# A change to a kernel

A Trainium2 kernel in raw Bass. Each change is traced through the code before it is run; then its result is given, and at the end why.

## The inputs

From the reference program:

~~~python
kernel_name = 'mk_vit_tower_d2_tok_img256_r4_9a2f83'
~~~

The reference program's inputs, by name, type and shape:

~~~text
x: float32 [4, 64, 128, 64]
L0_tok_W: float32 [64, 1152]
L0_attn_wq: float32 [1024, 64]
L0_attn_wkv: float32 [128, 64]
L0_attn_wo: float32 [64, 1024]
L0_attn_q_norm_w: float32 [64]
L0_attn_k_norm_w: float32 [64]
L0_ffn_router_w: float32 [8, 64]
L0_ffn_w1: float32 [8, 64, 64]
L0_ffn_b1: float32 [8, 64]
L0_ffn_w2: float32 [8, 64, 64]
L0_ffn_b2: float32 [8, 64]
L1_attn_Wq: float32 [64, 64]
L1_attn_bq: float32 [64]
L1_attn_Wk: float32 [64, 64]
L1_attn_bk: float32 [64]
L1_attn_Wv: float32 [64, 64]
L1_attn_bv: float32 [64]
L1_attn_Wl: float32 [64, 64]
L1_attn_bl: float32 [64]
L1_attn_gamma: float32 [64]
L1_attn_beta: float32 [64]
L1_ffn_gate_w: float32 [64, 8]
L1_ffn_gate_b: float32 [8]
L1_ffn_w1: float32 [8, 64, 256]
L1_ffn_b1: float32 [8, 256]
L1_ffn_w2: float32 [8, 256, 64]
L1_ffn_b2: float32 [8, 64]
~~~

## The kernel

This version passes the check below. Parts that the changes do not touch are left out, as marked.

~~~python
from contextlib import ExitStack
import numpy as np
import concourse.bass as bass
from concourse import mybir
F32 = mybir.dt.float32
BF16 = mybir.dt.bfloat16
I32 = mybir.dt.int32
U32 = mybir.dt.uint32
ALU = mybir.AluOpType
ACT = mybir.ActivationFunctionType
X = mybir.AxisListType.X
P = 128
IMAGES, CH, T, V = 4, 64, 128, 64
D = 64
PATCH, STRIDE = 16, 8
NPATCH = T // STRIDE
SEQ = V * NPATCH
TILES = SEQ // P
ALLT = IMAGES * TILES
FREQ = PATCH // 2 + 1
HEADS = 16
PAIRS = HEADS // 2
WINDOW = 128
CHUNK = 32
CHUNKS = SEQ // CHUNK
SPAN = WINDOW + CHUNK
EARLY = WINDOW // CHUNK
NQ = 4
# ... lines 29 to 39 left out
HALF = 512
Q_COLS, K_COLS, MOE_COLS, Q1_COLS = 0, 2 * PAIRS * P, 2 * (PAIRS + 1) * P, 2 * (PAIRS + 1) * P + E * D
# ... lines 42 to 49 left out
class Chain:
    def __init__(self, engine, sem):
        self.engine, self.sem, self.n = engine, sem, 0
    def step(self, ins):
        self.n += 1
        ins.then_inc(self.sem, 1)
        self.engine.wait_ge(self.sem, self.n)
def program(nc, inp, out, sent_rows, answered_rows):
    with ExitStack() as ctx:
        def sb(name, shape, dt=F32):
            return ctx.enter_context(nc.sbuf_tensor(name, shape, dt))
        def sem(name):
            return ctx.enter_context(nc.semaphore(name))
        ps = ctx.enter_context(nc.psum_tensor("ps", [P, 8, HALF], F32))
        bank = [ps[:, i, :] for i in range(8)]
        shapes = {k: (list(v.shape), v.dtype) for k, v in inp.items()}
        loaded = ["ident", "dft", "rope_cos", "rope_sin", "lower", "first_weight",
# ... lines 67 to 72 stand in the diff
            "p (o c) -> p o c", c=CH)
        sbuf["moe_w2"] = big2[:, 0, P:P + E // 2 * D].rearrange("p (k d) -> p k d", d=D)
        moe_b2_rows = big2[:, 0, P + E // 2 * D:P + E // 2 * D + E * D]
        proj_w = sbuf["proj_w"]
        moe_w2 = sb("moe_w2", [P, E // 2, P])
        row_of_t_rows = big2[:, 0, 0:P]
        window_mask_rows = big2[:, 1, 0:(EARLY + 1) * SPAN].rearrange("p (v k) -> p v k", k=SPAN)
        row_of_t = sb("row_of_t", [P, P], BF16)
        window_mask = sb("window_mask", [P, EARLY + 1, SPAN], BF16)
        ident, lower = sbuf["ident"], sbuf["lower"]
        qn, kn, wqk = sb("qn", [P, 1]), sb("kn", [P, 1]), sb("wqk", [P, 1])
        bq, bk = sb("bq", [P, 1]), sb("bk", [P, 1])
        bvcol, bvrep = sb("bvcol", [D, 1]), sb("bvrep", [D, P])
        blrow, gammarow, betarow = sb("blrow", [P, D]), sb("gammarow", [P, D]), sb("betarow", [P, D])
        vbias = sb("vbias", [P, D])
        gate_b = sb("gate_b", [P, E])
        both_halves = sb("both_halves", [P, D])
        part_rows = sb("part_rows", [P, P], BF16)
        moe_b2 = sb("moe_b2", [P, E * D], BF16)
# ... lines 92 to 116 left out
        xT = sb("xT", [P, HALF])
        qT = big1[:].rearrange("p a n -> p (a n)").rearrange("p (c a t) -> p c a t", a=PAIRS, t=CHUNK)
        sq = big2[:].rearrange("p a n -> p (a n)").rearrange("p (c a t) -> p c a t", a=PAIRS, t=CHUNK)
        oT = big2
        work = sb("work", [P, 4 * HALF])
        prod = xflat[:, 3 * SEQ:7 * SEQ].rearrange("p (a c n) -> p a c n", a=2, c=2)
        probs = work[:, 0:3 * NQ * SPAN].rearrange("p (a q k) -> p a q k", a=3, q=NQ)
        rq = sb("rq", [P, CHUNKS, 2, 2])
        rqflat = rq[:].rearrange("p c a e -> p (c a e)")
        kT = sb("kT", [P, WINDOW + SEQ])
        rk = sb("rk", [P, TILES])
        vwin = sb("vwin", [P, CHUNKS, D])
        xn = vwin[:, 0:TILES, :].rearrange("p (j w) d -> p j w d", w=2)
        xn_in_order = vwin[:, 0:TILES, :].rearrange("p (j w) d -> p w j d", w=2)
        vrem = sb("vrem", [P, CHUNKS, D])
        tmp, moe = vrem[:, 0:TILES, :], vrem[:, TILES:2 * TILES, :]
        turned = sb("turned", [P, 2 * HALF])
        pT = sb("pT", [P, 2, (NQ + 1) * P])
# ... lines 135 to 137 left out
        tokensT = work[:, 2 * HALF:3 * HALF]
# ... lines 139 to 142 left out
        sums_turned = pTr_own[:].rearrange("p a n -> p (a n)")
        newton = pTr_own
        small = sb("small", [P, 4, 4, NQ])
        lg = sb("lg", [P, 8, TILES, E])
        comb = sb("comb", [P, TILES, E])
        hT = big2[:].rearrange("p a b -> p (a b)")
        res = sb("res", [P, ALLT, D])
# ... lines 150 to 156 stand in the diff
            "v_dve", "kprod", "scores_done", "bias_ready", "exp_done", "scaled", "transposed",
            "pT_ready", "pTr_ready", "pv_done", "oT_ready", "wo_done", "sums_inverted",
# ... lines 159 to 169 stand in the diff
            return ap.unsqueeze(1).to_broadcast([ap.shape[0], n, ap.shape[1]])
        def layernorm(v, ch, src, dst, diff, work, stat, tiles):
            ch.step(v.tensor_reduce(stat[:, 0, :tiles], src, X, ALU.add))
            ch.step(v.tensor_scalar(stat[:, 1, :tiles], stat[:, 0, :tiles], 1.0 / D, None, ALU.mult))
            ch.step(v.tensor_tensor(diff, src, bc(stat[:, 1, :tiles], D), ALU.subtract))
            ch.step(v.tensor_tensor(work, diff, diff, ALU.mult))
            ch.step(v.tensor_reduce(stat[:, 2, :tiles], work, X, ALU.add))
            ch.step(v.tensor_scalar(stat[:, 3, :tiles], stat[:, 2, :tiles], 1.0 / D, LN_EPS, ALU.mult, ALU.add))
            one_over_root(v, ch, stat[:, 4, :tiles], stat[:, 3, :tiles])
            v.tensor_tensor(dst, diff.rearrange("p (w j) d -> p w j d", w=2),
                            bc(stat[:, 4, :tiles], D).rearrange("p (w j) d -> p w j d", w=2),
                            ALU.mult).then_inc(S["xn_ready"], 1)
        def one_over_root(v, ch, dst, x):
            n = x.shape[1]
            half, y, t = (newton[:, k, 0:n] for k in range(3))
            ch.step(v.tensor_scalar(half.bitcast(I32), x.bitcast(I32), 1, None, ALU.logical_shift_right))
            ch.step(v.tensor_scalar(y.bitcast(I32), half.bitcast(I32), -1.0, float(0x5F3759DF), ALU.mult, ALU.add))
            for k in range(3):
                ch.step(v.tensor_tensor(t, y, y, ALU.mult))
                ch.step(v.scalar_tensor_tensor(out=t, in0=t, scalar=-0.5, in1=x, op0=ALU.mult, op1=ALU.mult))
                ch.step(v.scalar_tensor_tensor(out=dst if k == 2 else y, in0=t, scalar=1.5, in1=y, op0=ALU.add,
# ... lines 191 to 205 left out
        def both_banks(first):
            return ps[:, first:first + 2, :].rearrange("p a n -> p (a n)")
        def turn_normed(pe, at):
            pe.wait_ge(S["xn_ready"], 1)
            for j in range(TILES // 2):
                ins = nc.tensor.transpose(bank[at + j // 2][:, P * (j % 2):P * (j % 2) + P], xn[:, j].rearrange("p w d -> p (w d)"), ident[:])
                if j % 2:
                    ins.then_inc(S["xT_psum"], 1)
        def turned_scalar(a, at):
            a.wait_ge(S["xT_psum"], 1)
            nc.scalar.activation(xT[:, 0:HALF // 2], bank[at][:, 0:HALF // 2], ACT.Copy)
        def turned_vector(v, at):
            v.wait_ge(S["xT_psum"], 2)
            v.tensor_copy(xT[:, HALF // 2:], bank[at + 1][:, 0:HALF // 2])
# ... lines 220 to 251 stand in the diff
                ch.step(v.memset(part_rows[:], 0.0))
                for row in (0, 32, 64):
                    v.memset(part_rows[row:row + 1, :], 1.0)
                v.memset(ones[:], 1.0)
                v.memset(ones_mean[:], 1.0 / (ALLT * P))
                v.memset(zeros[:], 0.0)
                v.memset(base[:], 0.0)
                v.memset(kT[:], 0.0)
# ... lines 260 to 266 stand in the diff
                split_bias(v, ch, moe_b2_rows, moe_b2, room[:, 0:E * D // 2].bitcast(BF16),
                           room[:, E * D:E * D + E * D // 2].bitcast(BF16), room[:, 2 * E * D:3 * E * D])
                v.tensor_tensor(both_halves[:], ident[:, 0:D], ident[:, D:P], ALU.add)
                for half in range(2):
                    r = slice(D * half, D * half + CHUNK)
                    v.tensor_copy(row_of_t[r], row_of_t_rows[r])
                    v.tensor_copy(window_mask[r], window_mask_rows[r])
                v.tensor_scalar(bq[:], bq[:], 1.0 / D, None, ALU.mult)
                ch.step(v.tensor_scalar(wqk[:], qn[:], kn[:, 0:1], float(np.sqrt(D)), ALU.mult, ALU.mult))
                ch.step(v.tensor_scalar(bvrep[:], zeros[0:D, :], bvcol[:, 0:1], None, ALU.add))
                v.sem_inc(S["h_ready"], 1)
# ... lines 278 to 280 left out
                v.tensor_tensor(vbias[:], bank[1][:, 0:D], blrow[:], ALU.add)
                ch.step(v.tensor_copy(wvl[:], bank[1][:, D:2 * D]))
            @block.tensor
            def _(pe):
                pe.wait_ge(S["tok_loaded"], 32)
                w = sbuf["tok_w"]
                for o in range(D):
                    for j in range(2):
                        ins = nc.tensor.matmul(bank[0][D * j:D * j + D, o * STRIDE:(o + 1) * STRIDE], w[:, o, :],
                                               sbuf["dft"][:, j * STRIDE:(j + 1) * STRIDE], start=True, stop=True)
                ins.then_inc(S["tok_done"], 1)
                pe.wait_ge(S["h_ready"], 1)
                nc.tensor.matmul(bank[1][:, 0:D], bvrep[:], sbuf["wl1"][:], start=True, stop=True)
                for r in range(2):
                    ins = nc.tensor.matmul(bank[1][half_rows(r), D:2 * D], sbuf["wvT1"][:], sbuf["wl1"][:], start=True,
# ... lines 296 to 306 stand in the diff
            sp.dma_start(xb[:], inp["x"][bass.ds(b, 1)].rearrange("b p r s -> (b p) r s")).then_inc(s, 16)
        def token_products(r):
            for w in range(2):
                ins = nc.tensor.matmul(bank[5][D * w:D * w + D, :], weff[:, r, :], xb[:, r, w * HALF:(w + 1) * HALF],
                                       start=(r == 0), stop=(r == STRIDE - 1))
            return ins
        def turn_halves(done):
            for j in range(TILES // 2):
                ins = nc.tensor.transpose(bank[3][:, P * j:P * j + P], tokensT[:, P * j:P * j + P], ident[:])
            ins.then_inc(done, 1)
        def tokens(block):
# ... lines 318 to 322 left out
            def _(a):
                a.wait_ge(S["tok_done"], 1)
                nc.scalar.activation(h[:].rearrange("p (w j) d -> p j w d", w=2),
                                     bank[3][:].rearrange("p (j w d) -> p j w d", w=2, d=D), ACT.Copy).then_inc(S["h_ready"], 1)
# ... lines 327 to 333 left out
        PAIR_ORDER = (PAIRS, *range(PAIRS))
# ... lines 335 to 337 left out
        ROPE = (sbuf["rope_cos"], sbuf["rope_sin"])
        def project(block):
            @block.tensor
            def _(pe):
                def k_sums():
                    pe.wait_ge(S["square_done"], 1)
                    for i in range(TILES):
                        ins = nc.tensor.matmul(bank[7][:, i:i + 1], k_squares[:, P * i:P * i + P],
                                               sbuf["by_head"][:, 0:1], start=True, stop=True)
                    ins.then_inc(S["v_psum"], 1)
                def token_values():
                    pe.wait_ge(S["v_dve"], 1)
                    for j in range(TILES // 2):
                        for w in range(2):
                            ins = nc.tensor.matmul(bank[6 + w][:, D * j:D * j + D], xT[half_rows(w), P * j:P * j + P],
                                                   sbuf["wv0"][half_rows(w), :], start=True, stop=True)
                    ins.then_inc(S["v_psum"], 1)
                def k_norms():
                    pe.wait_ge(S["v_act"], 1)
                    pe.wait_ge(S["k_root"], 1)
                    for w in range(2):
                        ins = nc.tensor.matmul(bank[6 + w][:], ones[:], diag[:, w * HALF:(w + 1) * HALF], start=True,
                                               stop=True)
                    ins.then_inc(S["v_psum"], 1)
                def q_sums(hh):
                    pe.wait_ge(S["square_done"], 5 + 4 * hh)
                    if hh == 0:
                        pe.wait_ge(S["v_dve"], 2)
                    else:
                        pe.wait_ge(S["q_root"], 2 * hh)
                    for w in range(2):
                        for a in range(4):
                            ins = nc.tensor.matmul(bank[6 + w][32 * a:32 * a + 32, :], sbuf["by_head"][:],
# ... lines 371 to 376 stand in the diff
                        if s >= 3:
                            pe.wait_ge(S["prod_done"], s - 2)
                            pe.wait_ge(S["square_done"], (s - 3) // 2 + 1)
                        first = (2 * PAIR_ORDER[u] + c) * P
                        both_products(2 * (s % 3), slice(first, first + P)).then_inc(S["proj_done"], 1)
                    if s == K_SUMS:
# ... lines 383 to 390 left out
            def _(a):
                for u, pair in enumerate(PAIR_ORDER):
                    a.wait_ge(S["prod_done"], 2 * u + 1)
                    src = both_banks(2 * (2 * u % 3))
                    if pair < PAIRS:
                        nc.scalar.activation(sq[:, :, pair, :], src.rearrange("p (c t) -> p c t", t=CHUNK),
                                             ACT.Square).then_inc(S["square_done"], 1)
                    else:
                        nc.scalar.activation(k_squares, src, ACT.Square).then_inc(S["square_done"], 1)
                    if 2 * u == K_VALUES:
                        a.wait_ge(S["v_psum"], 2)
                        nc.scalar.activation(values.rearrange("p (w n) d -> p w (n d)", w=2), ps[:, 6:8, 0:HALF // 2],
                                             ACT.Copy).then_inc(S["v_act"], 1)
            @block.sync
            def _(sp):
                n = 0
                sp.wait_ge(S["v_act"], 1)
                sp.wait_ge(S["set_ready"], 1)
                for s in range(NQ):
                    low = CHUNK * s
                    sp.dma_start(vwin[0:P - low, NQ + s::NQ, :], values[low:P, 0:TILES - 1, :]).then_inc(S["x_loaded"], 16)
                    n += 1
                    if s:
                        sp.dma_start(vwin[P - low:P, s::NQ, :], values[0:low, :, :]).then_inc(S["x_loaded"], 16)
                        n += 1
                for s in range(NQ):
                    for q in range(NQ):
                        sp.dma_start(vrem[CHUNK * q:CHUNK * q + CHUNK, s::NQ, :],
                                     values[CHUNK * s:CHUNK * s + CHUNK, :, :]).then_inc(S["x_loaded"], 16)
                        n += 1
                sp.wait_ge(S["x_loaded"], 16 * n)
            @block.vector
            def _(v):
                ch = Chain(v, S["dve_chain"])
                def q_sums(hh):
                    for w in range(2):
                        v.wait_ge(S["ssq_done"], 2 * hh + w + 1)
                        ch.step(v.transpose(sums_turned, bank[6 + w][:]))
                        v.sem_inc(S["q_root"], 1)
# ... lines 430 to 435 stand in the diff
                    if u >= 2:
                        v.wait_ge(S["rot_done"], u - 1)
                    v.tensor_tensor(prod[:, u % 2, c, :], both_banks(2 * (s % 3)), ROPE[c][:],
                                    ALU.mult).then_inc(S["prod_done"], 1)
                    if s == K_SUMS:
                        v.wait_ge(S["v_psum"], 1)
                        ch.step(v.tensor_scalar(rk[:], bank[7][:, 0:TILES], D * RMS_EPS, None, ALU.add))
                        v.sem_inc(S["v_dve"], 1)
                        one_over_root(v, ch, rk[:], rk[:])
                        v.tensor_tensor(diag[:].rearrange("p (i k) -> p i k", k=P), rows(ident[:], TILES), bc(rk[:], P),
# ... lines 446 to 455 left out
            def _(g):
                g.memset(vwin[:, 0:NQ, :], 0.0).then_inc(S["set_ready"], 1)
                for u, pair in enumerate(PAIR_ORDER):
                    g.wait_ge(S["prod_done"], 2 * u + 2)
                    dst, first, second = k_turned, prod[:, u % 2, 0, :], prod[:, u % 2, 1, :]
                    if pair < PAIRS:
                        dst = qT[:, :, pair, :]
                        first, second = (z.rearrange("p (c t) -> p c t", t=CHUNK) for z in (first, second))
                    g.tensor_tensor(dst, first, second, ALU.add).then_inc(S["rot_done"], 1)
        def windowed(block, b):
            @block.sync
            def _(sp):
                load_x(sp, b, S["x_loaded"])
                sp.wait_ge(S["x_loaded"], 16)
            def s_banks(c):
# ... lines 471 to 478 stand in the diff
            def _(pe):
                def scores(c):
                    if c >= 2:
                        pe.wait_ge(S["exp_done"], NQ * (c - 1))
                    variant = min(c, EARLY)
                    tiles = [bank[2 * (c % 2) + e][:, 0:2 * SPAN].rearrange("p (h k) -> p h k", h=2) for e in range(2)]
                    for e in range(2):
                        if c < EARLY:
                            mask, masked = rows(window_mask[half_rows(e), variant, :], 2), tiles[e]
                        else:
                            mask = window_mask[half_rows(e), variant].rearrange("p (g k) -> p g k", k=CHUNK)
                            mask = mask[:, ::SPAN // CHUNK - 1, :].unsqueeze(1).to_broadcast([D, 2, 2, CHUNK])
                            masked = tiles[e].rearrange("p h (g k) -> p h g k", k=CHUNK)[:, :, ::SPAN // CHUNK - 1, :]
                        nc.tensor.matmul(masked, row_of_t[half_rows(e)], mask, start=True, stop=True,
                                         skip_group_check=True)
                    for hh in range(2):
                        for e in range(2):
                            ins = nc.tensor.matmul(tiles[e][:, hh, :],
                                                   qT[half_rows(e), c, 4 * hh:4 * hh + 4, :].rearrange("p a t -> p (a t)"),
# ... lines 498 to 506 stand in the diff
                def turn(c):
# ... lines 508 to 515 stand in the diff
                def values(c):
                    pe.wait_ge(S["pT_ready"], c + 1)
                    if c >= 1:
                        pe.wait_ge(S["oT_ready"], c)
                    for own_keys in range(2):
                        for hh in range(2):
                            for e in range(2):
                                q = 2 * e + hh
                                o = bank[6 + hh][half_rows(e), 0:P]
                                r = slice(CHUNK * q, CHUNK * q + CHUNK)
                                if own_keys:
                                    ins = nc.tensor.matmul(o, vrem[r, c, :], pT[r, c % 2, NQ * P:], start=False, stop=True,
                                                           tile_position=(CHUNK * q, D * e), skip_group_check=True)
                                else:
                                    nc.tensor.matmul(o, vwin[:, c, :], pT[:, c % 2, P * q:P * q + P], start=True,
                                                     stop=True, skip_group_check=True)
                    ins.then_inc(S["pv_done"], 1)
                for n in range(CHUNKS + 4):
                    if n < CHUNKS:
                        scores(n)
                    if 3 <= n < CHUNKS + 3:
# ... lines 537 to 543 stand in the diff
                ch = Chain(v, S["dve_chain"])
                def add_out(i):
                    return v.tensor_tensor(h[:, i, :], h[:, i, :], wo_at(i), ALU.add)
                for n in range(CHUNKS + 3):
                    c = n
                    if c < CHUNKS:
                        v.wait_ge(S["scores_done"], c + 1)
                        ch.step(v.tensor_reduce(row_max(c),
                                                ps[:, s_banks(c), 0:2 * SPAN].rearrange("p e (h k) -> p e h k", h=2), X,
                                                ALU.max))
                        v.scalar_tensor_tensor(out=small[:, c % 4, 1, :].rearrange("p (e h) -> p e h", e=2),
                                               in0=row_max(c), scalar=-1.0, in1=rq[:, c], op0=ALU.mult,
                                               op1=ALU.mult).then_inc(S["bias_ready"], 1)
                    c = n - 3
                    if c >= 0:
# ... lines 559 to 566 stand in the diff
                    c = n - 1
                    if 0 <= c < CHUNKS:
# ... lines 569 to 574 stand in the diff
            @block.gpsimd
            def _(g):
                for c in range(CHUNKS):
                    g.wait_ge(S["sums_inverted"], c + 1)
                    if c >= 2:
                        g.wait_ge(S["transposed"], c - 1)
                    g.tensor_tensor(probs[:, c % 3, :, 0:P], probs[:, c % 3, :, 0:P], bc(small[:, c % 4, 3, :], P),
                                    ALU.mult)
                    g.tensor_tensor(own[:, c % 2, :].rearrange("p (q k) -> p q k", q=NQ), probs[:, c % 3, :, P:SPAN],
# ... lines 584 to 609 stand in the diff
            ch.step(v.tensor_tensor(cand, p, bc(top, E), ALU.is_ge))
            ch.step(v.tensor_tensor(cand, cand, rows(sbuf["first_weight"][:], tiles), ALU.mult))
            ch.step(v.tensor_reduce(best, cand, X, ALU.max))
            ch.step(v.tensor_tensor(hot, cand, bc(best, E), ALU.is_equal))
        def experts(block, b):
            @block.tensor
            def _(pe):
                for j in range(TILES // 2):
                    for w in range(2):
                        ins = nc.tensor.matmul(bank[6 + w][:, E * j:E * j + E], xT[half_rows(w), P * j:P * j + P],
                                               sbuf["router"][half_rows(w), :], start=True, stop=True)
                ins.then_inc(S["tok_done"], 1)
                def hidden(k):
                    if k >= 3:
                        pe.wait_ge(S["exp_done"], k - 3 + 2)
                    both_products(2 * (k % 3), slice(MOE_COLS + P * k, MOE_COLS + P * k + P)).then_inc(S["proj_done"], 1)
                def outputs(i):
                    if i == 0:
                        pe.wait_ge(S["h_ready"], 1)
                        pe.wait_ge(S["exp_done"], 1 + E // 2)
                    if i >= 2:
                        pe.wait_ge(S["prod_done"], i - 1)
                    nc.tensor.matmul(bank[6 + i % 2][:], part_rows[:], moe_b2[:], start=True, stop=True,
                                     skip_group_check=True)
                    for k in range(E // 2):
                        ins = nc.tensor.matmul(bank[6 + i % 2][:, P * k:P * k + P],
                                               hT[:, SEQ * k + P * i:SEQ * k + P * i + P], moe_w2[:, k, :], start=False,
                                               stop=True, skip_group_check=True)
                    ins.then_inc(S["pv_done"], 1)
                for k in range(E // 2):
                    hidden(k)
                for i in range(TILES):
                    outputs(i)
                for r in range(STRIDE):
                    ins = token_products(r)
                ins.then_inc(S["wo_done"], 1)
                turn_normed(pe, 1)
            @block.scalar
            def _(a):
                a.wait_ge(S["h_ready"], 1)
                nc.scalar.activation(lg[:, 1], lg[:, 0], ACT.Exp).then_inc(S["exp_done"], 1)
                for k in range(E // 2):
                    a.wait_ge(S["proj_done"], k + 1)
                    nc.scalar.activation(hT[:, SEQ * k:SEQ * (k + 1)], both_banks(2 * (k % 3)), ACT.Gelu,
                                         bias=sbuf["moe_b1"][:, k:k + 1]).then_inc(S["exp_done"], 1)
                a.wait_ge(S["wo_done"], 1)
                nc.scalar.activation(tokensT, bank[5][:], ACT.Copy)
                turned_scalar(a, 1)
            @block.vector
            def _(v):
                ch = Chain(v, S["dve_chain"])
                v.wait_ge(S["tok_done"], 1)
                logits = ps[:, 6:8, 0:TILES // 2 * E].rearrange("p w (j e) -> p w j e", e=E)
# ... lines 663 to 665 left out
                v.sem_inc(S["h_ready"], 1)
                v.wait_ge(S["exp_done"], 1)
# ... lines 668 to 680 left out
                for i in range(TILES):
                    v.wait_ge(S["pv_done"], i + 1)
# ... lines 683 to 687 left out
                v.wait_ge(S["set_ready"], 1)
# ... lines 689 to 692 left out
            def _(g):
                by_half = h[:].rearrange("p (w j) d -> p w j d", w=2)
                g.tensor_tensor(by_half, by_half, xn_in_order, ALU.add).then_inc(S["set_ready"], 1)
# ... lines 696 to 703 left out
        def full(block, b):
            @block.tensor
            def _(pe):
                for n, first in enumerate((Q1_COLS, K1_COLS)):
                    both_products(2 * n, slice(first, first + P)).then_inc(S["proj_done"], 1)
# ... lines 709 to 713 left out
                def scores(i):
# ... lines 715 to 717 left out
                    if i >= 2:
                        pe.wait_ge(S["exp_done"], i - 1)
# ... lines 720 to 723 left out
                def turn(i):
                    pe.wait_ge(S["exp_done"], i + 1)
                    if i == 0:
                        pe.wait_ge(S["v_act"], 1)
                    else:
                        pe.wait_ge(S["pT_ready"], i)
# ... lines 730 to 735 left out
                def values(i):
                    pe.wait_ge(S["pT_ready"], i + 1)
                    pe.wait_ge(S["pTr_ready"], i + 1)
                    if i >= 2:
                        pe.wait_ge(S["last"], i - 1)
# ... lines 741 to 743 left out
                    ins.then_inc(S["pv_done"], 1)
# ... lines 745 to 752 left out
            def _(a):
                a.wait_ge(S["proj_done"], 1)
                nc.scalar.activation(qT1, both_banks(0), ACT.Identity, bias=bq[:, 0:1],
                                     scale=1.0 / D).then_inc(S["h_ready"], 1)
                a.wait_ge(S["proj_done"], 3)
                nc.scalar.activation(v1.rearrange("p (w j) d -> p w (j d)", w=2), ps[:, 4:6, 0:HALF // 2],
                                     ACT.Copy).then_inc(S["v_act"], 1)
                for n in range(TILES + 1):
                    if n < TILES:
                        a.wait_ge(S["bias_ready"], n + 1)
                        if n >= 2:
                            a.wait_ge(S["transposed"], 2 * n - 2)
                        nc.scalar.activation(p1[:, n % 2, :], both_banks(2 * (n % 2)), ACT.Exp, bias=st[:, 1, n:n + 1],
                                             accum_out=st[:, 2, n:n + 1]).then_inc(S["exp_done"], 1)
                    i = n - 1
                    if i >= 0:
                        a.wait_ge(S["transposed"], 2 * i + 1)
                        if i >= 2:
                            a.wait_ge(S["pv_done"], i - 1)
                        nc.scalar.activation(pT1[:, i % 2, 0:HALF], bank[4][:], ACT.Copy).then_inc(S["pTr_ready"], 1)
            @block.vector
            def _(v):
                ch = Chain(v, S["dve_chain"])
                v.wait_ge(S["proj_done"], 2)
                v.tensor_scalar(kT1, both_banks(2), bk[:, 0:1], None, ALU.add).then_inc(S["square_done"], 1)
                for n in range(TILES + 2):
                    if n < TILES:
                        v.wait_ge(S["scores_done"], n + 1)
                        v.tensor_reduce(st[:, 1, n:n + 1], both_banks(2 * (n % 2)), X, ALU.max,
                                        negate=True).then_inc(S["bias_ready"], 1)
                    i = n - 1
                    if 0 <= i < TILES:
                        v.wait_ge(S["transposed"], 2 * i + 2)
                        if i >= 2:
                            v.wait_ge(S["pv_done"], i - 1)
                        v.tensor_copy(pT1[:, i % 2, HALF:], bank[5][:]).then_inc(S["pT_ready"], 1)
                        ch.step(v.reciprocal(st[:, 0, i:i + 1], st[:, 2, i:i + 1]))
                    i = n - 2
                    if i >= 0:
                        v.wait_ge(S["pv_done"], i + 1)
                        v.scalar_tensor_tensor(out=hl_row(b, i), in0=bank[6 + i % 2][:, 0:D], scalar=st[:, 0, i:i + 1],
                                               in1=vbias[:], op0=ALU.mult, op1=ALU.add).then_inc(S["last"], 1)
# ... lines 795 to 798 left out
        def batchnorm(block):
            @block.sync
            def _(sp):
                for dst, k in ((ffn_w, "ffn_w"), (ffn_w2, "ffn_w2"), (ffn_b1, "ffn_b1"), (spare_rows, "spare_rows")):
                    sp.dma_start(dst, inp[k]).then_inc(S["x_loaded"], 16)
                sp.dma_start(ffn_b2.rearrange("p e d -> p (e d)"),
                             inp["ffn_b2"].to_broadcast([P, E * D])).then_inc(S["x_loaded"], 16)
                for k in range(E):
                    sp.dma_start(sent_rows[CAPACITY * k:CAPACITY * (k + 1), :].rearrange("(p t) d -> p t d", p=P),
                                 zeros[:, 0:D].unsqueeze(1).to_broadcast([P, CAPACITY // P, D])).then_inc(S["zero_done"], 16)
                sp.wait_ge(S["x_loaded"], 16 * 5)
                sp.wait_ge(S["zero_done"], 16 * E)
            q4 = [slice(TILES * g, TILES * g + TILES) for g in range(IMAGES)]
            @block.tensor
            def _(pe):
                for step in range(2):
                    if step:
                        pe.wait_ge(S["square_done"], 1)
                    src = (hl, big1_tok)[step]
# ... lines 818 to 826 left out
            def _(v):
# ... lines 828 to 831 left out
                v.sem_inc(S["h_ready"], 1)
# ... lines 833 to 864 left out
        def routed(block):
            @block.tensor
            def _(pe):
# ... lines 868 to 882 left out
                pe.wait_ge(S["bias_ready"], 1)
# ... lines 884 to 905 left out
                def outputs(e):
                    pe.wait_ge(S["hid_act"], e + 1)
                    pe.wait_ge(S["hid_dve"], e + 1)
                    if e >= 2:
                        pe.wait_ge(S["y_ready"], e - 1)
                    for j in range(PER_EXPERT):
                        for f in range(2):
                            ins = nc.tensor.matmul(bank[6 + e % 2][:, D * j:D * j + D], hid[:, e % 2, f, P * j:P * j + P],
                                                   ffn_w2[:, 2 * e + f, :], start=(f == 0), stop=(f == 1))
                    ins.then_inc(S["y_psum"], 1)
# ... lines 916 to 922 left out
            def _(a):
                for k in range(PAIR_TILES // 4):
                    a.wait_ge(S["xT_psum"], k + 1)
                    nc.scalar.activation(xn_turned[:, 4 * k:4 * k + 4, :].rearrange("p j n -> p (j n)"), bank[k][:],
                                         ACT.Copy).then_inc(S["xT_act"], 1)
                a.wait_ge(S["h_ready"], 1)
                nc.scalar.activation(la[1], la[0], ACT.Exp).then_inc(S["exp_done"], 1)
                for k in range(0, HALF_TILES // 4, 2):
                    a.wait_ge(S["turned_back"], k + 1)
                    nc.scalar.activation(came_turned[:, 4 * k:4 * k + 4, :].rearrange("p j n -> p (j n)"), bank[k][:],
                                         ACT.Copy).then_inc(S["low_done"], 1)
                for e in range(E):
# ... lines 935 to 938 left out
                    nc.scalar.activation(in_order(e, 0), both(n), ACT.Relu,
                                         bias=ffn_b1[:, n:n + 1]).then_inc(S["hid_act"], 1)
            @block.vector
            def _(v):
# ... lines 943 to 961 left out
                v.sem_inc(S["h_ready"], 1)
                v.wait_ge(S["exp_done"], 1)
# ... lines 964 to 967 left out
                v.sem_inc(S["bias_ready"], 1)
# ... lines 969 to 972 left out
                src, dst = la[5], la[6]
                ch.step(v.tensor_copy(src, total))
                step = 1
                while step < ALLT:
                    v.tensor_copy(dst[:, 0:step, :], src[:, 0:step, :])
                    ch.step(v.tensor_tensor(dst[:, step:, :], src[:, step:, :], src[:, :ALLT - step, :], ALU.add))
                    src, dst = dst, src
                    step *= 2
                ch.step(v.tensor_tensor(dst, src, total, ALU.subtract))
                ch.step(v.tensor_tensor(src, dst, count, ALU.add))
                ch.step(v.tensor_tensor(dst, src, la[4], ALU.mult))
                ch.step(v.tensor_reduce(sa[5], dst, X, ALU.max))
# ... lines 985 to 996 left out
                v.sem_inc(S["slots_ready"], 1)
# ... lines 998 to 1003 left out
                v.sem_inc(S["slots_ready"], 1)
# ... lines 1005 to 1021 left out
                for gg in range(GROUPS):
# ... lines 1023 to 1033 left out
                    v.tensor_tensor(y_out[:, gg, :], y_finite, res[:, at, :].rearrange("p i d -> p (i d)"),
                                    ALU.add).then_inc(S["last"], 1)
# ... lines 1036 to 1048 left out
            def _(sp):
                sp.wait_ge(S["sent"], 16 * ALLT)
                back = sent_rows[0:E * CAPACITY, :].rearrange("(p t h) d -> p t (h d)", h=2, t=HALF_TILES)
                for k in range(CHUNKS_X):
                    sp.dma_start(came[:, 4 * k:4 * k + 4, :], back[:, 4 * k:4 * k + 4, :]).then_inc(S[f"back{k}"], 16)
                store = answered_rows.rearrange("(p e j) d -> p e j d", e=E, j=PER_EXPERT)
                for e in range(E):
                    sp.wait_ge(S["y_ready"], e + 1)
                    sp.dma_start(store[:, e], answers[:, e]).then_inc(S["stored"], 16)
                for gg in range(GROUPS):
                    sp.wait_ge(S["last"], gg + 1)
                    sp.dma_start(out[:, gg * G:gg * G + G, :], y_out[:, gg, :].rearrange(
                        "p (i d) -> p i d", d=D)).then_inc(S["x_loaded"], 16)
                sp.wait_ge(S["x_loaded"], 16 * GROUPS)
        stage(setup)
        with nc.Fori(0, IMAGES) as b:
            stage(tokens)
            stage(project)
# ... lines 1067 to 1073 stand in the diff
    c = {"ident": np.eye(P, dtype=f), "lower": np.triu(np.ones((P, P), f))}
    k, n = np.arange(FREQ)[:, None], np.arange(PATCH)[None, :]
    ang = 2 * np.pi * k * n / PATCH
    c["dft"] = (np.concatenate([np.cos(ang), -np.sin(ang)]) / np.sqrt(PATCH)).astype(f)
    freqs = (f(10000.0) ** (f(-2.0) * np.arange(D // 2, dtype=f) / f(D))).astype(f)
    theta = np.arange(SEQ, dtype=f)[None, :] * np.repeat(freqs, 2)[:, None]
# ... lines 1080 to 1082 left out
    t = np.arange(CHUNK)
    c["row_of_t"] = np.tile(np.eye(CHUNK, dtype=f), (1, NQ))
    j = np.arange(SPAN)
    m = np.zeros((CHUNK, EARLY + 1, SPAN))
    for v in range(EARLY + 1):
        ok = (j[None] >= t[:, None]) & (j[None] <= t[:, None] + WINDOW) & (j[None] >= WINDOW - CHUNK * v)
# ... lines 1089 to 1094 left out
def layouts(i):
# ... lines 1096 to 1100 left out
    wq = a["L0_attn_wq"].reshape(PAIRS, 2, D, D)
    wk = a["L0_attn_wkv"][:D]
    q = np.stack([wq, wq[:, :, swap]], axis=1).transpose(4, 0, 1, 2, 3).reshape(D, 2 * PAIRS * P)
# ... lines 1104 to 1106 left out
    return {
        "x": np.concatenate([x, np.concatenate([x[..., STRIDE:], np.repeat(x[..., -1:], STRIDE, -1)], -1)],
                            axis=1)[[*range(IMAGES), 0]].reshape(IMAGES + 1, P, SEQ, STRIDE).transpose(0, 1, 3, 2),
        "tok_w": a["L0_tok_W"].reshape(D, 2 * FREQ, CH).transpose(1, 0, 2),
        "wv0": two(a["L0_attn_wkv"][D:].T),
        "wo0": a["L0_attn_wo"].reshape(D, PAIRS, P).transpose(2, 1, 0),
        "q_norm": a["L0_attn_q_norm_w"].reshape(D, 1), "k_norm": a["L0_attn_k_norm_w"].reshape(D, 1),
# ... lines 1114 to 1117 left out
        "moe_w2": a["L0_ffn_w2"].reshape(E // 2, P, D).transpose(1, 0, 2),
        "moe_b2": a["L0_ffn_b2"].reshape(1, E * D),
        "bq1": a["L1_attn_bq"].reshape(D, 1), "bk1": a["L1_attn_bk"].reshape(D, 1),
        "bv1": a["L1_attn_bv"].reshape(D, 1),
        "wvT1": a["L1_attn_Wv"].T, "wl1": a["L1_attn_Wl"],
        "bl1": a["L1_attn_bl"].reshape(1, D), "gamma": a["L1_attn_gamma"].reshape(1, D),
        "beta": a["L1_attn_beta"].reshape(1, D), "gate_b": a["L1_ffn_gate_b"].reshape(1, E),
# ... lines 1125 to 1129 left out
def kernel(**inputs):
# ... lines 1131 to 1134 left out
    for name, a in {**constants(), **layouts(inputs)}.items():
        a = np.ascontiguousarray(a)
        arrays[f"in_{name}"] = a
        args[name] = nc.dram_tensor(f"in_{name}", a.shape, mybir.dt.from_np(a.dtype), kind="ExternalInput").ap()
# ... lines 1139 to 1144 left out
~~~

## The check

Each version is built for the chip and then run in the instruction-level simulator with its race detector on. The run must end, and the outputs must be finite and agree with the reference within bounds. A version can fail by a data race, a semaphore race, a deadlock, NaN or inf, wrong values, a read of memory that it has not written, or a refusal by the build. The simulator fills memory that was never written with NaN and refuses most reads of bytes that still belong to an earlier tile.

## Change 1, to the kernel above

~~~diff
--- before.py
+++ after.py
@@ -67,6 +67,7 @@
                   "tok_w", "by_head", "wv0", "wo0", "router", "moe_b1", "moe_w2", "wvT1", "wl1", "proj_w"]
         big1 = sb("big1", [P, PAIRS, SEQ])
         big2 = sb("big2", [P, PAIRS, SEQ])
+        early = ("ident", "wvT1", "wl1", "moe_w2")
         aside = ("tok_w", "moe_w2")
         sbuf = {k: sb("s_" + k, *shapes[k]) for k in loaded if k not in aside}
         sbuf["tok_w"] = big1[0:2 * FREQ, 0:D * CH // SEQ, :].rearrange("p a n -> p (a n)").rearrange(
@@ -150,7 +151,7 @@
         hl = sb("hl", [P, ALLT, D])
         base = sb("base", [P, E])
         mean_row, var_row = sb("mean_row", [P, D]), sb("var_row", [P, D])
-        first_sem = sem("const_loaded")
+        later_sem = sem("later_loaded")
         sems = {n: sem(n) for n in [
             "set_ready", "tok_loaded", "w_loaded", "x_loaded", "high_done", "rest_done", "low_done", "tok_done", "h_ready", "dve_chain", "cos_done", "q_root", "k_root", "xn_ready", "xT_psum",
             "xT_act", "xT_dve", "proj_done", "square_done", "prod_done", "rot_done", "ssq_done", "v_psum", "v_act",
@@ -159,11 +160,12 @@
             "zero_done", "slots_ready", "sent", *(f"back{k}" for k in range(CHUNKS_X)), "turned_back", "hid_act",
             "hid_dve", "y_psum", "y_ready", "stored", *(f"got{k}" for k in range(GROUPS)), "last"]}
         S = sems
-        clear = range(first_sem.num, S["last"].num + 1)
-        def stage(build):
+        late = [k for k in loaded if k not in early and k not in ("tok_w", "dft")]
+        LATER = 16 * (len(late) + 5)
+        def stage(build, first=later_sem.num + 1):
             with nc.Block() as block:
                 build(block)
-            nc.all_engine_barrier(sems_to_clear=clear)
+            nc.all_engine_barrier(sems_to_clear=range(first, S["last"].num + 1))
         def bc(ap, n):
             return ap.unsqueeze(2).to_broadcast([ap.shape[0], ap.shape[1], n])
         def rows(ap, n):
@@ -220,32 +222,33 @@
         def setup(block):
             @block.sync
             def _(sp):
-                n = 0
                 for k in ("tok_w", "dft"):
                     sp.dma_start(sbuf[k] if k in aside else sbuf[k][:], inp[k]).then_inc(S["tok_loaded"], 16)
-                for k in loaded:
-                    if k in ("tok_w", "dft"):
-                        continue
-                    sp.dma_start(sbuf[k] if k in aside else sbuf[k][:], inp[k]).then_inc(first_sem, 16)
+                n = 0
+                for k in early:
+                    sp.dma_start(sbuf[k] if k in aside else sbuf[k][:], inp[k]).then_inc(S["w_loaded"], 16)
+                    n += 1
+                sp.dma_start(bvcol[:], inp["bv1"]).then_inc(S["w_loaded"], 16)
+                n += 1
+                for dst, src in ((moe_b2_rows, "moe_b2"), (blrow[:], "bl1")):
+                    sp.dma_start(dst, inp[src].to_broadcast([P, inp[src].shape[1]])).then_inc(S["w_loaded"], 16)
                     n += 1
                 for half in range(2):
                     r = slice(D * half, D * half + D)
                     for dst, src in ((row_of_t_rows, "row_of_t"), (window_mask_rows, "window_mask")):
-                        sp.dma_start(dst[D * half:D * half + CHUNK], inp[src]).then_inc(first_sem, 16)
+                        sp.dma_start(dst[D * half:D * half + CHUNK], inp[src]).then_inc(S["w_loaded"], 16)
                         n += 1
-                    for dst, src in ((qn, "q_norm"), (kn, "k_norm"), (bq, "bq1"), (bk, "bk1")):
-                        sp.dma_start(dst[r, :], inp[src]).then_inc(first_sem, 16)
+                    for dst, src in ((qn, "q_norm"), (kn, "k_norm"), (bq, "bq1")):
+                        sp.dma_start(dst[r, :], inp[src]).then_inc(S["w_loaded"], 16)
                         n += 1
-                sp.dma_start(bvcol[:], inp["bv1"]).then_inc(first_sem, 16)
-                n += 1
-                for dst, src in ((blrow, "bl1"), (gammarow, "gamma"), (betarow, "beta"), (gate_b, "gate_b"),
-                                 (moe_b2_rows, "moe_b2")):
-                    sp.dma_start(dst[:] if dst is not moe_b2_rows else dst, inp[src].to_broadcast([P, inp[src].shape[1]])).then_inc(first_sem, 16)
-                    n += 1
-                load_x(sp, 0, first_sem)
-                n += 1
-                sp.wait_ge(first_sem, 16 * n)
-                sp.sem_inc(S["x_loaded"], 1)
+                for k in late:
+                    sp.dma_start(sbuf[k][:], inp[k]).then_inc(later_sem, 16)
+                for half in range(2):
+                    sp.dma_start(bk[D * half:D * half + D, :], inp["bk1"]).then_inc(later_sem, 16)
+                for dst, src in ((gammarow, "gamma"), (betarow, "beta"), (gate_b, "gate_b")):
+                    sp.dma_start(dst[:], inp[src].to_broadcast([P, inp[src].shape[1]])).then_inc(later_sem, 16)
+                sp.wait_ge(S["w_loaded"], 16 * n)
+                sp.sem_inc(S["set_ready"], 1)
             @block.vector
             def _(v):
                 ch = Chain(v, S["dve_chain"])
@@ -260,7 +263,7 @@
                 v.memset(row_of_t[:], 0.0)
                 v.memset(window_mask[:], 0.0)
                 ch.step(v.memset(moe_w2[:], 0.0))
-                v.wait_ge(S["x_loaded"], 1)
+                v.wait_ge(S["set_ready"], 1)
                 for r in range(2):
                     v.tensor_copy(moe_w2[D * r:D * r + D, :, D * r:D * r + D], sbuf["moe_w2"][D * r:D * r + D])
                 room = big2[:, 6:8, :].rearrange("p a n -> p (a n)")
@@ -296,11 +299,13 @@
                                            stop=True)
                 ins.then_inc(S["proj_done"], 1)
                 pe.wait_ge(S["xn_ready"], 1)
+                pe.wait_ge(S["x_loaded"], 16)
                 for r in range(STRIDE):
                     ins = token_products(r)
                 ins.then_inc(S["prod_done"], 1)
             @block.scalar
             def _(a):
+                load_x(nc.scalar, 0, S["x_loaded"])
                 a.wait_ge(S["prod_done"], 1)
                 nc.scalar.activation(tokensT, bank[5][:], ACT.Copy)
         def load_x(sp, b, s):
@@ -371,6 +376,7 @@
                                                    sq[:, w * CHUNKS // 2:(w + 1) * CHUNKS // 2, 4 * hh + a, :],
                                                    start=True, stop=True)
                         ins.then_inc(S["ssq_done"], 1)
+                pe.wait_ge(later_sem, LATER)
                 for s in range(Q_SUMS[1] + 1):
                     if s < UNITS:
                         u, c = divmod(s, 2)
@@ -430,6 +436,7 @@
                         ch.step(v.tensor_scalar(rq[:, w * CHUNKS // 2:(w + 1) * CHUNKS // 2, :, hh],
                                                 sums_turned.rearrange("p (c e) -> p c e", e=32)[:, :, 0:2], D * RMS_EPS,
                                                 None, ALU.add))
+                v.wait_ge(later_sem, LATER)
                 for s in range(UNITS):
                     u, c = divmod(s, 2)
                     v.wait_ge(S["proj_done"], s + 1)
@@ -471,8 +478,6 @@
                 return slice(2 * (c % 2), 2 * (c % 2) + 2)
             def row_max(c):
                 return ps[:, s_banks(c), HALF - 2:HALF]
-            def added(c):
-                return c % 4 == 3 and c >= 7
             def wo_at(i):
                 return bank[5][:, HALF - D * (1 + i % 2):HALF - D * (i % 2)]
             @block.tensor
@@ -498,9 +503,9 @@
                                                    kT[half_rows(e), CHUNK * c:CHUNK * c + SPAN], start=False, stop=True,
                                                    skip_group_check=True)
                     ins.then_inc(S["scores_done"], 1)
-                def out_product(i):
+                def out_product(i, quarter):
                     pe.wait_ge(S["oT_ready"], NQ * (i + 1))
-                    for p in range(PAIRS):
+                    for p in range(2 * quarter, 2 * quarter + 2):
                         ins = nc.tensor.matmul(wo_at(i), oT[:, p, P * i:P * i + P], sbuf["wo0"][:, p, :], start=(p == 0),
                                                stop=(p == PAIRS - 1), skip_group_check=True)
                     return ins
@@ -508,8 +513,8 @@
                     pe.wait_ge(S["scaled"], c + 1)
                     if c >= 1:
                         pe.wait_ge(S["pT_ready"], c)
-                    if added(c):
-                        out_product((c - 7) // 4)
+                    if c >= 5:
+                        out_product((c - 5) // 4, (c - 5) % 4)
                     for q in range(NQ):
                         nc.tensor.transpose(bank[4][:, P * q:P * q + P], probs[:, c % 3, q, 0:P], ident[:])
                     nc.tensor.transpose(bank[5][:, 0:P], own[:, c % 2, :], ident[:]).then_inc(S["transposed"], 1)
@@ -537,7 +542,11 @@
                         turn(n - 3)
                     if n >= 4:
                         values(n - 4)
-                out_product(TILES - 1).then_inc(S["wo_done"], 1)
+                pe.wait_ge(S["pT_ready"], CHUNKS)
+                out_product(TILES - 2, 3).then_inc(S["wo_done"], 1)
+                for quarter in range(4):
+                    ins = out_product(TILES - 1, quarter)
+                ins.then_inc(S["wo_done"], 1)
                 turn_normed(pe, 1)
             @block.vector
             def _(v):
@@ -559,8 +568,8 @@
                         v.wait_ge(S["transposed"], c + 1)
                         if c >= 2:
                             v.wait_ge(S["pv_done"], c - 1)
-                        if added(c):
-                            add_out((c - 7) // 4)
+                        if c >= 8 and c % 4 == 0:
+                            add_out((c - 8) // 4)
                         v.tensor_copy(pT[:, c % 2, :],
                                       ps[:, 4:6, :].rearrange("p a n -> p (a n)")[:, 0:(NQ + 1) * P]).then_inc(
                                           S["pT_ready"], 1)
@@ -569,6 +578,8 @@
                         v.wait_ge(S["exp_done"], NQ * (c + 1))
                         v.reciprocal(small[:, c % 4, 3, :], small[:, c % 4, 2, :]).then_inc(S["sums_inverted"], 1)
                 v.wait_ge(S["wo_done"], 1)
+                add_out(TILES - 2)
+                v.wait_ge(S["wo_done"], 2)
                 ch.step(add_out(TILES - 1))
                 layernorm(v, ch, h[:], xn_in_order, tmp, moe, st, TILES)
                 turned_vector(v, 1)
@@ -584,26 +595,25 @@
                                     bc(small[:, c % 4, 3, :], CHUNK), ALU.mult).then_inc(S["scaled"], 1)
             @block.scalar
             def _(a):
-                for n in range(CHUNKS + 4):
-                    c = n - 4
-                    if c >= 0:
-                        a.wait_ge(S["pv_done"], c + 1)
-                        nc.scalar.activation(
-                            oT[:, :, CHUNK * c:CHUNK * (c + 1)].rearrange("p (h a) t -> p h a t", h=2),
-                            ps[:, 6:8, 0:P].rearrange("p h (a t) -> p h a t", t=CHUNK),
-                            ACT.Copy).then_inc(S["oT_ready"], 1)
-                    c = n
-                    if c < CHUNKS:
-                        a.wait_ge(S["bias_ready"], c + 1)
-                        if c >= 3:
-                            a.wait_ge(S["transposed"], c - 2)
-                        for e in range(2):
-                            for hh in range(2):
-                                q = 2 * e + hh
-                                nc.scalar.activation(probs[:, c % 3, q, :],
-                                                     bank[2 * (c % 2) + e][:, SPAN * hh:SPAN * hh + SPAN], ACT.Exp,
-                                                     bias=small[:, c % 4, 1, q:q + 1], scale=rq[:, c, e, hh:hh + 1],
-                                                     accum_out=small[:, c % 4, 2, q:q + 1]).then_inc(S["exp_done"], 1)
+                def outputs(c):
+                    a.wait_ge(S["pv_done"], c + 1)
+                    nc.scalar.activation(oT[:, :, CHUNK * c:CHUNK * (c + 1)].rearrange("p (h a) t -> p h a t", h=2),
+                                         ps[:, 6:8, 0:P].rearrange("p h (a t) -> p h a t", t=CHUNK),
+                                         ACT.Copy).then_inc(S["oT_ready"], 1)
+                for c in range(CHUNKS):
+                    a.wait_ge(S["bias_ready"], c + 1)
+                    if c >= 3:
+                        a.wait_ge(S["transposed"], c - 2)
+                    for q in range(NQ):
+                        if q == 2 and c >= 4:
+                            outputs(c - 4)
+                        e, hh = divmod(q, 2)
+                        nc.scalar.activation(probs[:, c % 3, q, :],
+                                             bank[2 * (c % 2) + e][:, SPAN * hh:SPAN * hh + SPAN], ACT.Exp,
+                                             bias=small[:, c % 4, 1, q:q + 1], scale=rq[:, c, e, hh:hh + 1],
+                                             accum_out=small[:, c % 4, 2, q:q + 1]).then_inc(S["exp_done"], 1)
+                for c in range(CHUNKS - 4, CHUNKS):
+                    outputs(c)
                 turned_scalar(a, 1)
         def first_argmax(v, ch, p, top, cand, best, hot, tiles):
             ch.step(v.tensor_reduce(top, p, X, ALU.max))
@@ -1067,7 +1077,7 @@
             stage(lambda block: windowed(block, b + 1))
             stage(lambda block: experts(block, b))
             stage(lambda block: full(block, b))
-        stage(batchnorm)
+        stage(batchnorm, later_sem.num)
         stage(routed)
 def constants():
     f = np.float32
~~~

### Trace

1. Hunks in order.
 - `early` names four constants.
 - `first_sem` becomes `later_sem` ("later_loaded"), at the same place ahead of the `S` list.
 - `clear` goes. `stage(build, first=later_sem.num + 1)` now clears from `first`, and `LATER = 16 * (len(late) + 5)`.
 - Setup loads split: early ones on `w_loaded`, late ones on `later_sem`, the ready flag on `set_ready`. The vector wait moves to `set_ready`.
 - `load_x` for image 0 moves to the ScalarE queue on `x_loaded`, and the setup PE gains a wait for 16.
 - `project` PE and vector wait for `LATER`.
 - `windowed`: `out_product` is cut into quarters in bank 5, with a new `add_out` schedule, tail and `wo_done` counts. ScalarE moves `outputs` between exps q=1 and q=2.
 - `stage(batchnorm, later_sem.num)`.

2. Early count. The loads are `ident, wvT1, wl1, moe_w2` (4), `bvcol` (1), `moe_b2` and `bl1` (2), and per half 2+3, twice (10). That makes n = 17, each with its `n += 1`, so the wait is for 272. After `v.wait_ge(S["set_ready"], 1)` the printed vector lines read `moe_w2`, `moe_b2_rows`, `ident`, the row and mask scratch, `bq`, `qn`, `kn`, `bvcol` and `blrow`. All are early. PE reads `wl1` and `wvT1` after `h_ready`, which follows that wait. Lines 278 to 280 are left out.

3. Late count. `late` is rope_cos, rope_sin, lower, first_weight, by_head, wv0, wo0, router, moe_b1, proj_w: 10. The five extra are two `bk` halves, gamma, beta and gate_b. That is 15 DMAs and `LATER` = 240, waited for only at the full total. The destinations are tensors of their own, because the `aside` pair is excluded; no late DMA lands in big1 or big2.

4. Can `later_sem` be cleared while its DMAs are in flight? The default range starts one above it, so setup's barrier leaves it alone. In the loop it stays at 240, and every trip's wait holds. Only batchnorm clears it, after the loop barriers. Inside `project`, PE waits before reading `by_head`, `wv0` and `proj_w`, and vector waits before `ROPE`. Stages after `project` stand behind its barrier, so `wo0`, `router`, `moe_b1` and `bk` are ordered. Printed `tokens` lines use `ident` only; some lines there are left out.

5. First x load. ScalarE issues it before its `prod_done` wait, so there is no circular wait. PE holds at `pe.wait_ge(S["x_loaded"], 16)` before `token_products`, and nothing else increments `x_loaded` in setup. The transfer is a plain copy, legal from that queue.

6. ScalarE reordering: can it deadlock? Trip c=7 waits for bias_ready 8 and transposed 5, runs q=0 and q=1, then `outputs(3)` waits for pv_done 4. PE supplies that at n=7: scores(7) needs exp_done 24 (chunk 5), turn(4) needs scaled 5, and values(3) needs pT_ready 4 and oT_ready 3, the latter from trip 6. None needs q=2 of chunk 7. At PE n=8, turn(5) runs `out_product(0, 0)` and needs oT_ready 4, which trip 7 gives. The last trip, c=31, asks for pv_done 28, reached at PE n=31. The four tail calls make oT_ready 32. No cycle forms, and the order of the exp increments is unchanged.

7. Quarter coverage. c=5..8 give tile 0, quarters 0 to 3; c=31 gives i=6, quarter 2. The tail does (6,3) and all of tile 7. `add_out(0)` runs at c=8 after transposed 9, hence after quarter 3; c=28 adds tile 5; the tail adds 6 and 7. Every matmul and every add is present once.

8. Does a partial sum survive from one quarter to the next? `wo_at(0)` is bank 5, columns 448:512. At c=5, p=0 has `start=(p == 0)` true and p=1 accumulates. Then, in the same `turn(5)`, comes `nc.tensor.transpose(bank[5][:, 0:P], own[:, c % 2, :], ident[:])`: the same bank, output on all 128 partitions. At c=6, p=2 comes with start false.
 The Trainium skill's PSUM page says that a `first_mm` matmul clears the written bits, not the data, of the whole 2 KiB bank over the quadrants it writes, and that a later matmul without it overwrites where the bit is clear.

9. Does this transpose carry that flag? The call shows no argument for it. The transposes into `bank[4][:, P * q:P * q + P]` rewrite the same columns for every chunk, with no other starting matmul in bank 4 in this stage, and their results are copied as fresh values. An fp32 transpose (`work` and `ident` are fp32) that added onto set bits would pile up chunks. So they overwrite, which fits the start flag; the builder's default itself is not printed. The bank-wide clear is already relied on in `scores`: for c >= 4 the starting mask matmul covers only the outer 32-key groups, and the middle columns, written two chunks earlier, must be overwritten by start=False products.

10. Consequence by hand. c=5 holds p0+p1 and then its bits are cleared. At c=6, p=2 overwrites, p=3 adds, and the transpose clears again. At c=7 only p4+p5 remain. At c=8, p=6 overwrites and p=7 adds, and `add_out(0)` reads p6+p7. Six of eight head pairs are lost. Tiles 1 to 5 repeat this. Tile 6 keeps only p6+p7 too, since turn(31)'s transpose precedes `out_product(6, 3)`. Tile 7 runs its quarters unbroken and is right. The earlier form had all eight p together before the transpose. Old data stays finite, so no NaN arises; `h` is wrong for seven of eight tiles.

11. Bank 5 inside the loop: `turn(c)` waits for pT_ready c before the quarter, and the vector copy comes after `add_out`, so these accesses are ordered.

12. Tail of bank 5. `out_product(TILES - 2, 3)` raises wo_done to 1 and vector runs `add_out(6)`, reading columns 448:512. PE goes on to tile 7 in columns 384:448, waiting only for oT_ready 32. That count comes from ScalarE, and no semaphore orders it after `add_out(6)`. Bytes are disjoint, but bank and quadrants are shared, and the skill's PSUM page counts a matmul write against a VectorE read there as a collision. The added pT_ready wait covers only the earlier copy. PE's wait for ScalarE's last output may let the short add finish first, so overlap depends on timing.

13. Weighing: the setup split and the ScalarE move close. The cleared accumulation happens on every schedule and starts at chunk 6. The unordered bank 5 read at the tail is a second fault, possible rather than certain, and could be reported first if the detector judges banks by order alone. The forecast is finite, wrong outputs.

Verdict before the run: it gives wrong values (chance of passing: 10 in 100).

### Result

The version failed with a data race.

~~~text
PsumBankConflict: PSUM bank conflict (core 0): DVE READ(ps) and the earlier PE WRITE(ps) both use PSUM bank 5, partitions 0-31, and nothing orders them: the earlier instruction is PE instruction #897 and engine DVE is only synchronized with PE instructions through #889.
Prior Instruction I-1632 :  PE Matmult out=[dt.float32@ps_set+2944:[[4096, 128], [1, 64]]] in=[dt.float32@s_wo0_set+448:[[512, 128], [1, 64]], dt.float32@big2_set+8064:[[8192, 128], [1, 128]]] start_tensor_calc=False stop_tensor_calc=True tile_size=(128, 128) tile_position=(0, 0)  update:S[wo_done]++1
Current Instruction I-1933 : DVE TensorTensor wait:S[wo_done]>=1 out=[dt.float32@h_set+384:[[512, 128], [1, 64]]] in=[dt.float32@h_set+384:[[512, 128], [1, 64]], dt.float32@ps_set+3008:[[4096, 128], [1, 64]]] op=AluOpType.add 
~~~

## Trying a fix

Step 12 found this: PE's I-1632 writes tile 7 at ps+2944, I-1933 is `add_out(6)` reading ps+3008, both bank 5, and `wo_done>=1` orders neither. Tile 7 moves to bank 4, free after `pT_ready` 32. Steps 8 to 10's lost quarters are mended by adding each separately.

~~~diff
--- before.py
+++ after.py
@@ -480,5 +480,5 @@
                 return ps[:, s_banks(c), HALF - 2:HALF]
             def wo_at(i):
-                return bank[5][:, HALF - D * (1 + i % 2):HALF - D * (i % 2)]
+                return bank[5 - i // (TILES - 1)][:, HALF - D * (1 + i % 2):HALF - D * (i % 2)]
             @block.tensor
             def _(pe):
@@ -507,6 +507,7 @@
                     pe.wait_ge(S["oT_ready"], NQ * (i + 1))
                     for p in range(2 * quarter, 2 * quarter + 2):
-                        ins = nc.tensor.matmul(wo_at(i), oT[:, p, P * i:P * i + P], sbuf["wo0"][:, p, :], start=(p == 0),
-                                               stop=(p == PAIRS - 1), skip_group_check=True)
+                        ins = nc.tensor.matmul(wo_at(i), oT[:, p, P * i:P * i + P], sbuf["wo0"][:, p, :],
+                                               start=(p == 0 or (i < TILES - 1 and p % 2 == 0)),
+                                               stop=(p % 2 == 1), skip_group_check=True)
                     return ins
                 def turn(c):
@@ -569,6 +570,6 @@
                         if c >= 2:
                             v.wait_ge(S["pv_done"], c - 1)
-                        if c >= 8 and c % 4 == 0:
-                            add_out((c - 8) // 4)
+                        if c >= 5:
+                            ch.step(add_out((c - 5) // 4))
                         v.tensor_copy(pT[:, c % 2, :],
                                       ps[:, 4:6, :].rearrange("p a n -> p (a n)")[:, 0:(NQ + 1) * P]).then_inc(
~~~

Bank 4 was last read by the vector copy that `pT_ready` 32 covers, so tile 7 meets no reader. Chunks 5 to 31 add 27 quarters, the tail adds the 28th, and tile 7 still accumulates unbroken. `ch.step` orders the repeated updates of `h`; `transposed` and `pT_ready` fence each read of bank 5 in the chunk loop. The risk left is a fault in the setup split or an omitted line, or a rounding difference; both seem small. Chance of passing: 86 in 100.

The patched version passed the check.

The pass confirms the three hunks together, not run on a chip and none tested alone: moving tile 7 to bank 4 cures the reported conflict, and the loss of quarters was never shown by a run. Given up is the single add per tile: tiles 0 to 6 now take four each. The wait from `ch.step` on each add is likely more order than needed, since `transposed` already stands behind the previous `pT_ready`.

## Why change 1 failed

The deciding rule, in the message and in the Trainium skill's PSUM page, is that bank and quadrant count, not address, so disjoint columns protect nothing. In the kernel before change 1 `add_out(6)` ran at c=31 before the copy that raised `pT_ready` to 32, and `values(31)` waited for that count before the tail product. On a chip an actual overlap raises the collision error and corrupts data, by that page; the wait for ScalarE may hide it, but guarantees nothing.

The trace in hindsight. Step 12 found the very pair. Step 13 went wrong in the weighing: it put "The cleared accumulation happens on every schedule" above a read called "possible rather than certain". The detector judges the order given by semaphores, and that order is missing on every schedule. Such a report also comes while the program runs, before outputs are compared. Step 13 left this as an "if" ("if the detector judges banks by order alone"); the message's "nothing orders them" settles it.

Steps 8 to 10 remain likely: the failing run shows no values, the transpose's flag is not printed, and no run kept the split accumulation with the race cured. The patched version lacks that hazard, since each quarter of tiles 0 to 6 starts its own group and is added to `h` before the next, while tile 7 accumulates in bank 4 with no transpose between its quarters. The other recounts hold: 17 early loads, `LATER` 240, quarter coverage.

To carry over. When a tail is split so that another engine reads a PSUM bank while PE goes on to other columns of it in the same quadrants, look for an order from the reader back to PE, by one semaphore or by a chain of them through other engines. Without it the race detector objects whatever the timing, and before any wrong value is compared; a different bank for the later product, as in the patch, removes the need.
